# A change to a kernel

A Trainium2 kernel in raw Bass. Each change is traced through the code before it is run; then its result is given, and at the end why.

## The inputs

From the reference program:

~~~python
kernel_name = 'mk_xattn_ffn_d1_seqx_r8_41d876'
~~~

The reference program's inputs, by name, type and shape:

~~~text
x: float32 [4, 256, 256]
ctx_1024: float32 [4, 256, 128]
L0_xattn_in_proj_w: float32 [256, 128]
L0_xattn_conv_w: float32 [256, 4]
L0_xattn_conv_b: float32 [256]
L0_xattn_x_proj_w: float32 [40, 256]
L0_xattn_dt_proj_w: float32 [256, 8]
L0_xattn_dt_proj_b: float32 [256]
L0_xattn_A_log: float32 [256, 16]
L0_xattn_D: float32 [256]
L0_ffn_wg: float32 [8, 256]
L0_ffn_gate_w: float32 [8, 256, 512]
L0_ffn_up_w: float32 [8, 256, 512]
L0_ffn_down_w: float32 [8, 512, 256]
L0_ffn_shared_gate_w: float32 [256, 512]
L0_ffn_shared_up_w: float32 [256, 512]
L0_ffn_shared_down_w: float32 [512, 256]
~~~

## The kernel

This version passes the check below. Parts that the changes do not touch are left out, as marked.

~~~python
from contextlib import ExitStack
import concourse.bass as bass
from concourse import mybir
F32 = mybir.dt.float32
F32R = mybir.dt.float32r
BF16 = mybir.dt.bfloat16
I32 = mybir.dt.int32
ALU = mybir.AluOpType
ACT = mybir.ActivationFunctionType
AX_X = mybir.AxisListType.X
P = 128
B = 4
L = 256
TL = L // P
G = 2
GB = B // G
T = GB * L
TT = T // P
DM = 128
H = 256
KH = H // P
NS = 16
DR = 8
DC = 4
I = 512
E = 8
EPS = 1e-5
IC = I // P
X = E + 1
SLOTS = X * IC
UNITS = NS * KH
PAIR = 2 * IC
MATS = 3
MAT_COLS = KH * I
GATE, UP, DOWN = range(MATS)
SUMS_AHEAD = (2, 1)
BC = 2 * NS
PARTS = 3
XP = PARTS * BC + DR
SEED = 0x5F3759DF
CUTS = (2, 6, 10)
EARLY = 3
LATE = KH
PAIRS = E // 2
assert UNITS == (E // 2) * PAIR and (I // P) * H == MAT_COLS
C_INW = 0
C_TAPS = C_INW + H
C_IDENT = C_TAPS + DC * H
C_RANK = C_IDENT + P
C_SEL = C_RANK + E
C_CONVB = C_SEL + BC + 1
C_DTB = C_CONVB + KH
C_ALOG = C_DTB + KH
C_D = C_ALOG + KH * NS
C_XPW = C_D + KH
C_WG = C_XPW + KH * XP
C_END = C_WG + KH * E
def build(nc, x, ctx_t, params, dt_w, weights, out):
    with ExitStack() as stack:
        def sb(name, shape, dt=F32):
            return stack.enter_context(nc.sbuf_tensor(name, shape, dt))
        def ps(name, shape):
            return stack.enter_context(nc.psum_tensor(name, shape, F32))
        def sem(name):
            return stack.enter_context(nc.semaphore(name))
        w_raw = [sb(f"w_raw{m}", [P, MAT_COLS]) for m in range(MATS)]
        w_hi = [[sb(f"w_hi{i}{m}", [P, MAT_COLS], F32R) for m in range(MATS)] for i in range(2)]
        w_lo = [[sb(f"w_lo{i}{m}", [P, MAT_COLS], F32R) for m in range(MATS)] for i in range(2)]
        par = sb("par", [P, C_END])
        dtw = sb("dtw", [DR, H])
        x_sb = sb("x_sb", [P, B, TL, H])
        ctx_sb = sb("ctx_sb", [P, B, DC - 1 + L])
        sel = sb("sel", [PARTS * BC, BC + 1], BF16)
# ... lines 74 to 93 left out
        yg = sb("yg", [P, KH, T])
        x2 = yg[:, :, :].rearrange("p k t -> p (k t)").rearrange("p (t h) -> p t h", t=TT)
        x2_s = step_ln
        x2_hi = [sb(f"x2_hi{g}", [P, KH, T], F32R) for g in range(G)]
        x2_lo = [sb(f"x2_lo{g}", [P, KH, T], F32R) for g in range(G)]
        stats = sb("stats", [P, TT, 6])
        mv = sb("mv", [P, TT, 2])
        ve = sb("ve", [P, TT])
        yi = sb("yi", [P, TT], I32)
        nr = sb("nr", [P, TT])
        logit = sb("logit", [P, TT, E])
        prob = sb("prob", [P, TT, E])
        pick = sb("pick", [P, TT, E])
        pick2 = sb("pick2", [P, TT, E])
        rest = sb("rest", [P, TT, E])
        small = sb("small", [P, 6, TT])
        wts = [sb(f"wts{g}", [P, TT, E]) for g in range(G)]
        tanh_g = [sb(f"tanh_g{i}", [P, T]) for i in range(2)]
        gated = sb("gated", [P, T])
        hid = [sb(f"hid{i}", [P, T]) for i in range(2)]
        hid_hi = [sb(f"hid_hi{i}", [P, T], F32R) for i in range(2)]
        hid_lo = [sb(f"hid_lo{i}", [P, T], F32R) for i in range(2)]
        in_wk = sb("in_wk", [P, DC, H])
        ident = par[:, C_IDENT:C_IDENT + P]
# ... lines 118 to 125 left out
        ps_up = [ps(f"ps_up{i}", [P, T]) for i in range(2)]
        ps_y = [ps(f"ps_y{i}", [P, TT // 2, H]) for i in range(2)]
        ps_b = ps("ps_b", [P, T])
        ps_c = ps("ps_c", [P, T])
# ... lines 130 to 146 left out
        step_exp_done = sem("step_exp_done")
        step_w_done = sem("step_w_done")
        ln_done = sem("ln_done")
        step_rest_done = sem("step_rest_done")
        step_log_done = sem("step_log_done")
        delta_done = sem("delta_done")
        du_done = sem("du_done")
        z_done = sem("z_done")
        tanh_z_done = sem("tanh_z_done")
        gate2_done = sem("gate2_done")
        gated_z_done = sem("gated_z_done")
        acc_ready = sem("acc_ready")
        yg_done = sem("yg_done")
        yt_done = sem("yt_done")
        x2_done = sem("x2_done")
        x2t_done = sem("x2t_done")
        x2_s_done = sem("x2_s_done")
        x2_hi_done = sem("x2_hi_done")
        x2_lo_done = sem("x2_lo_done")
        logits_done = sem("logits_done")
        shifted = sem("shifted")
        exp_done = sem("exp_done")
        out_stored = sem("out_stored")
        pre_link = sem("pre_link")
        post_link = sem("post_link")
        b_done = sem("b_done")
        c_done = sem("c_done")
        decay_done = sem("decay_done")
        drive_done = [sem(f"drive_done{k}") for k in range(KH)]
        b_taken = sem("b_taken")
        scan_done = sem("scan_done")
        part_done = sem("part_done")
        sum_done = [sem(f"sum_done{k}") for k in range(KH)]
        gu_done = sem("gu_done")
        tanh_done = sem("tanh_done")
        gated_done = sem("gated_done")
        hid_done = sem("hid_done")
        hid_hi_done = sem("hid_hi_done")
        hid_lo_done = sem("hid_lo_done")
        down_done = sem("down_done")
        w_hi_done = sem("w_hi_done")
        split_done = sem("split_done")
        y_taken = sem("y_taken")
        batch_down = sem("batch_down")
        batch_final = sem("batch_final")
        block = stack.enter_context(nc.Block())
        def split_job(r, last):
            at = r % IC
            if at == IC - 1 and last < 1:
                return 2, GATE
            if at < 2 and last < 2:
                return 1, UP + at
            return None
        @block.sync
        def _(sp):
            x_tiles = x.rearrange("b (t p) h -> p b t h", p=P)
            out_tiles = out.rearrange("b (t p) h -> p b t h", p=P)
            pad = DC - 1
            sp.dma_start(par[:, 0:C_IDENT], params[:, 0:C_IDENT]).then_inc(conv_w_in, 16)
            sp.dma_start(ctx_sb[:, 0:GB, pad:], ctx_t[:, 0:GB, :]).then_inc(ctx0_in, 16)
            sp.dma_start(par[:, C_IDENT:], params[:, C_IDENT:]).then_inc(par_in, 16)
            sp.dma_start(dtw[:, :], dt_w).then_inc(par_in, 16)
            sp.dma_start(x_sb[:, 0:GB].rearrange("p b t h -> p (b t) h"),
                         x_tiles[:, 0:GB].rearrange("p b t h -> p (b t) h")).then_inc(x0_in, 16)
            sp.dma_start(ctx_sb[:, GB:B, pad:], ctx_t[:, GB:B, :]).then_inc(rest_in, 16)
            sp.dma_start(x_sb[:, GB:B].rearrange("p b t h -> p (b t) h"),
                         x_tiles[:, GB:B].rearrange("p b t h -> p (b t) h")).then_inc(rest_in, 16)
            def load(n, e, m):
                sp.dma_start(w_raw[m][:, :], weights[e, m]).then_inc(w_in[m], 16)
            for m in range(MATS):
                load(0, 0, m)
            for first, end in ((1, X), (X, G * X)):
                with sp.Fori(first, end) as n:
                    for m in range(MATS):
                        sp.wait_ge(split_done, (n - 1) * MATS + m + 1)
                        load(n, n if first == 1 else n - X, m)
            for b in range(B):
                if b < B - GB:
                    sp.wait_ge(y_taken, (b // GB + 1) * X + 1)
                else:
                    sp.wait_ge(batch_final, b - (B - GB) + 1)
                sp.dma_start(out_tiles[:, b], x_sb[:, b]).then_inc(out_stored, 16)
            sp.wait_ge(out_stored, 16 * B)
        @block.tensor
        def _(pe):
            def convolve(g, halves=range(KH)):
                for k in halves:
                    if g == 0:
                        pe.wait_ge(in_wk_done, k + 1)
                    else:
                        pe.wait_ge(conv_taken, (g - 1) * KH + k + 1)
                    bank = ps_y[k][:, :, :].rearrange("p t h -> p (t h)")
                    for b in range(GB):
                        for j in range(DC):
                            mm = nc.tensor.matmul(bank[:, b * L:(b + 1) * L], in_wk[:, j, k * P:(k + 1) * P],
                                                  ctx_sb[:, g * GB + b, j:j + L], start=(b == 0 and j == 0),
                                                  stop=(j == DC - 1), skip_group_check=True)
                    mm.then_inc(conv_done, 1)
            def x_proj(g, halves=range(KH)):
                if g > 0 and halves[0] == 0:
                    pe.wait_ge(dt_rows_done, g)
                    pe.wait_ge(rows_done, g)
                for k in halves:
                    pe.wait_ge(u_done, g * KH + k + 1)
                    mm = nc.tensor.matmul(ps_up[0][0:XP, :], xp_w[:, k, :], u[g][:, k, :],
                                          start=(k == 0), stop=(k == KH - 1))
                if halves[-1] == KH - 1:
                    mm.then_inc(xdbl_done, 1)
            def dt_proj(g, halves=range(KH)):
                pe.wait_ge(dt_rows_done, g + 1)
                for k in halves:
                    if g > 0:
                        pe.wait_ge(abs_done, (g - 1) * KH + k + 1)
                    nc.tensor.matmul(ps_gate[k][:, :], dtw[:, k * P:(k + 1) * P], dt_rows[:, :],
                                     start=True, stop=True).then_inc(dtp_done, 1)
            def spread(g, n, bank, first, done):
                nc.tensor.matmul(bank[:, :], sel[:, bass.ds(n + first, 1)].to_broadcast([PARTS * BC, P]),
                                 rows[g][:, :], start=True, stop=True).then_inc(done, 1)
            def spread_b(g, n):
                pe.wait_ge(drive_done[1], g * NS + n + 1)
                if g == 0:
                    pe.wait_ge(b_taken, n + 1)
                else:
                    pe.wait_ge(drive_done[0], g * NS + n + 1)
                spread(g, n, ps_b, 0, b_done)
            def spread_c(g, n):
                pe.wait_ge(part_done, g * UNITS + n * KH + 2)
                spread(g, n, ps_c, NS, c_done)
            def sum_init():
                pe.wait_ge(acc_ready, 1)
                nc.tensor.matmul(ps_sum[:, :], ident, u[0][:, 0, :], start=True, stop=True, skip_group_check=True)
            def sum_unit(n, odd):
                pe.wait_ge(part_done, n * KH + 3)
                nc.tensor.matmul(ps_sum[:, :], ident, part_odd[:, :] if odd else part[0][:, :], start=False,
                                 stop=True, skip_group_check=True).then_inc(sum_done[0], 1)
            def states_of_0(first, end):
                with pe.Fori(0, (end - first) // 2) as m:
                    for odd in (1, 0):
                        n = m * 2 + (first + 1 - odd)
                        spread_c(0, n)
                        spread_b(0, n + 1)
                        sum_unit(n - 1, 1 - odd)
            def spreads(g, first, end):
                with pe.Fori(first, end) as n:
                    spread_b(g, n)
                    spread_c(g, n)
            def transpose_y(g):
                pe.wait_ge(yg_done, g + 1)
                for b in range(GB):
                    bank = ps_post[g][b][:, :].rearrange("p (t h) -> p t h", t=TL)
                    for t in range(TL):
                        for k in range(KH):
                            at = b * L + t * P
                            mm = nc.tensor.transpose(bank[:, t, k * P:(k + 1) * P], yg[:, k, at:at + P], ident)
                mm.then_inc(yt_done, 1)
            def transpose_x2(g):
                for t in range(TT):
                    pe.wait_ge(x2_done, g * TT + t + 1)
                    for k in range(KH):
                        at = k * L + t % TL * P
                        mm = nc.tensor.transpose(ps_post[g][t // TL][:, at:at + P], x2[:, t, k * P:(k + 1) * P], ident)
                    if t % TL == TL - 1:
                        mm.then_inc(x2t_done, 1)
            def logits(g):
                for t in range(TT):
                    if t % TL == 0:
                        pe.wait_ge(x2_s_done, g * GB + t // TL + 1)
                    for k in range(KH):
                        mm = nc.tensor.matmul(ps_logits[g][:, t * E:(t + 1) * E], x2_s[:, k, t * P:(t + 1) * P],
                                              wg[:, k, :], start=(t == 0 and k == 0), stop=(k == KH - 1),
                                              skip_group_check=True)
                mm.then_inc(logits_done, 1)
            def gate_up(g, p, r):
                c, at, i = g * SLOTS + p * PAIR + r, r % IC, (r // IC + g) % 2
                if at == 0:
                    pe.wait_ge(split_done, expert(g, p, r) * MATS + UP + 1)
                pe.wait_ge(hid_done, c + 1)
                for bank, m in ((ps_gate[r % 2], GATE), (ps_up[r % 2], UP)):
                    todo = [(w, act, k) for w, act in ((w_hi, x2_hi), (w_lo, x2_hi), (w_hi, x2_lo)) for k in range(KH)]
                    for n, (w, act, k) in enumerate(todo):
                        col = k * I + at * P
                        if isinstance(p, int) and (p, r, m, n) == (0, 0, GATE, 2 * KH):
                            pe.wait_ge(x2_lo_done, g + 1)
                        mm = nc.tensor.matmul(bank[:, :], w[i][m][:, col:col + P], act[g][:, k, :],
                                              start=(n == 0), stop=(n == len(todo) - 1))
                mm.then_inc(gu_done, 1)
            def down(g, p, r):
                c, at, i = g * SLOTS + p * PAIR + r, r % IC, (r // IC + g) % 2
                if at == 0:
                    pe.wait_ge(split_done, expert(g, p, r) * MATS + DOWN + 1)
                    pe.wait_ge(y_taken, expert(g, p, r) + 1)
                pe.wait_ge(hid_lo_done, c + 3)
                for t in range(TT):
                    for n, (h, w) in enumerate(((hid_hi, w_hi), (hid_hi, w_lo), (hid_lo, w_hi))):
                        mm = nc.tensor.matmul(ps_y[t // 2][:, t % 2, :], h[r % 2][:, t * P:(t + 1) * P],
                                              w[i][DOWN][:, at * H:(at + 1) * H],
                                              start=(at == 0 and n == 0 and t % 2 == 0),
                                              stop=(at == IC - 1 and n == 2), skip_group_check=True)
                    if g == G - 1 and isinstance(p, int) and (p, r) == (PAIRS, IC - 1) and t % TL == TL - 1:
                        mm.then_inc(batch_down, 1)
                    elif t == TT - 1:
                        mm.then_inc(down_done, 1)
            def expert(g, p, r):
                return g * X + p * 2 + r // IC
            def pair(g, p, states):
                for r in range(PAIR):
                    ahead = states and r % KH == 1
                    n = EARLY + p * (PAIR // KH) + (r + 1) // KH
                    if ahead:
                        spread_b(1, n)
                    gate_up(g, p, r + 2)
                    if ahead:
                        spread_c(1, n)
                    down(g, p, r)
            pe.wait_ge(setup_pool, 1)
            pe.wait_ge(ctx0_in, 16)
            convolve(0)
            pe.wait_ge(par_in, 32)
            x_proj(0)
            dt_proj(0)
            pe.wait_ge(rest_in, 32)
            convolve(1, [0])
            pe.wait_ge(rows_done, 1)
            pe.wait_ge(setup_pool, 4)
            spreads(0, 0, 1)
            convolve(1, [1])
            spread_b(0, 1)
            sum_init()
            states_of_0(1, CUTS[0] + 1)
            x_proj(1, [0])
            states_of_0(CUTS[0] + 1, CUTS[0] + 3)
            x_proj(1, [1])
            states_of_0(CUTS[0] + 3, CUTS[1] + 1)
            dt_proj(1, [0])
            states_of_0(CUTS[1] + 1, CUTS[1] + 3)
            dt_proj(1, [1])
            states_of_0(CUTS[1] + 3, NS - 1)
            spread_c(0, NS - 1)
            pe.wait_ge(rows_done, G)
            pe.wait_ge(b_taken, NS + 1)
            spread_b(1, 0)
            sum_unit(NS - 2, 0)
            sum_unit(NS - 1, 1)
            spread_c(1, 0)
            pe.wait_ge(abs_done, G * KH)
            transpose_y(0)
            spread_b(1, 1)
            transpose_x2(0)
            spread_c(1, 1)
            spread_b(1, 2)
            logits(0)
            spread_c(1, 2)
            pe.wait_ge(x2_hi_done, 1)
            gate_up(0, 0, 0)
            spreads(1, EARLY, EARLY + 1)
            gate_up(0, 0, 1)
            for g in range(G):
                pair(g, 0, states=g == 0)
                with pe.Fori(1, PAIRS - 1) as p:
                    pair(g, p, states=g == 0)
                for r in range(PAIR):
                    gate_up(g, PAIRS - 1, r + 2)
                    down(g, PAIRS - 1, r)
                    if g == 0 and r == LATE:
                        transpose_y(1)
                    if g == 0 and r == LATE + 4:
                        transpose_x2(1)
                for r in range(IC):
                    if r < 2:
                        gate_up(g, PAIRS, r + 2)
                    elif g + 1 < G:
                        if r == 2:
                            pe.wait_ge(x2_hi_done, g + 2)
                        gate_up(g + 1, 0, r - 2)
                    down(g, PAIRS, r)
                    if g == 0 and r == 1:
                        logits(1)
        @block.scalar
        def _(act):
            def take_conv(g):
                for k in range(KH):
                    act.wait_ge(conv_done, g * KH + k + 1)
                    if g > 0:
                        act.wait_ge(delta_done, (g - 1) * KH + k + 1)
                    bank = ps_y[k][:, :, :].rearrange("p t h -> p (t h)")
                    nc.scalar.activation(conv_h[:, k, :], bank, ACT.Identity, bias=convb[:, k:k + 1], scale=0.5)
                    nc.scalar.activation(tanh_u[:, k, :], bank, ACT.Tanh, bias=convb[:, k:k + 1],
                                         scale=0.5).then_inc(conv_taken, 1)
            def take_z(g):
                act.wait_ge(z_done, g + 1)
                nc.scalar.activation(tanh_z[:, :, :], z[:, :, :], ACT.Tanh, scale=0.5).then_inc(tanh_z_done, 1)
            def take_rows(g):
                act.wait_ge(xdbl_done, g + 1)
                nc.scalar.copy(dt_rows[:, :], ps_up[0][PARTS * BC:XP, :]).then_inc(dt_rows_done, 1)
                nc.scalar.copy(rows[g][:, :], ps_up[0][0:PARTS * BC, :]).then_inc(rows_hi_done, 1)
# ... lines 442 to 454 left out
            def unit_decay(g, n, k):
                v = g * UNITS + n * KH + k
                act.wait_ge(scan_done, v + 1)
                dst = decay[k][:, :, 1:L]
                nc.scalar.activation(dst, delta[g][:, k, :].rearrange("p (b l) -> p b l", b=GB)[:, :, 1:L], ACT.Exp,
                                     scale=a_neg[:, k, bass.ds(n, 1)]).then_inc(decay_done, 1)
            def take_b(n):
                act.wait_ge(b_done, n + 1)
                act.wait_ge(drive_done[0], n + 1)
                nc.scalar.copy(b_row[:, :], ps_b[:, :]).then_inc(b_taken, 1)
            def decays(g, first, end):
                with act.Fori(first, end) as n:
                    if g == 0:
                        take_b(n)
                    act.wait_ge(delta_done, (g + 1) * KH)
                    for k in range(KH):
                        unit_decay(g, n, k)
            def take_x2(g):
                for b in range(GB):
                    act.wait_ge(x2t_done, g * GB + b + 1)
                    nc.scalar.copy(x2_s[:, :, b * L:(b + 1) * L],
                                   ps_post[g][b][:, :].rearrange("p (k l) -> p k l", k=KH)).then_inc(x2_s_done, 1)
                act.wait_ge(x2_s_done, (g + 1) * GB)
                nc.scalar.copy(x2_hi[g][:, :, :], x2_s[:, :, :]).then_inc(x2_hi_done, 1)
            def router_exp(g):
                act.wait_ge(shifted, g + 1)
                nc.scalar.activation(prob[:, :, :], logit[:, :, :], ACT.Exp).then_inc(exp_done, 1)
            def split_hi(n, i, m):
                act.wait_ge(w_in[m], (n + 1) * 16)
                if not (isinstance(n, int) and n < 2):
                    if m == DOWN:
                        act.wait_ge(down_done, (n - 1) * IC + 2)
                    else:
                        act.wait_ge(gu_done, (n - 1) * IC)
                nc.scalar.copy(w_hi[i][m][:, :], w_raw[m][:, :]).then_inc(w_hi_done, 1)
            def gate_tanh(g, q, r):
                act.wait_ge(gu_done, g * SLOTS + q + 1)
                nc.scalar.activation(tanh_g[r % 2][:, :], ps_gate[r % 2][:, :], ACT.Tanh, scale=0.5).then_inc(tanh_done, 1)
            def round_hid(g, q, r):
                c = g * SLOTS + q
                act.wait_ge(hid_done, c + 3)
                act.wait_ge(down_done, c + 1)
                nc.scalar.copy(hid_hi[r % 2][:, :], hid[r % 2][:, :]).then_inc(hid_hi_done, 1)
            def slot(g, p, r, last=0, units=False):
                gate_tanh(g, p * PAIR + r, r)
                if units:
                    unit_decay(1, EARLY + p * (PAIR // KH) + r // KH, r % KH)
                if split_job(r, last):
                    ahead, m = split_job(r, last)
                    split_hi(g * X + p * 2 + r // IC + ahead, (r // IC + ahead + g) % 2, m)
                round_hid(g, p * PAIR + r, r)
            act.wait_ge(par_in, 32)
            nc.scalar.activation(a_neg[:, :, :], par[:, C_ALOG:C_D].rearrange("p (k n) -> p k n", k=KH),
# ... lines 508 to 532 left out
            for g in range(G):
                for r in range(PAIR):
                    slot(g, 0, r, units=g == 0)
                with act.Fori(1, PAIRS - 1) as p:
                    for r in range(PAIR):
                        slot(g, p, r, units=g == 0)
                for r in range(PAIR):
                    slot(g, PAIRS - 1, r, last=g * (r // IC), units=g == 0 and r < LATE)
                for r in range(IC):
                    slot(g, PAIRS, r, last=2 * g)
                    if g == 0 and r == 0:
                        take_x2(1)
# ... lines 545 to 547 left out
        def _(pool):
# ... lines 549 to 553 left out
            for k in range(KH):
                pool.sem_inc(sum_done[k], SUMS_AHEAD[k])
                pool.sem_inc(drive_done[k], 1)
            pool.sem_inc(hid_lo_done, 2)
            def start_sum(g):
                pool.wait_ge(xdbl_done, g + 1)
                pool.wait_ge(du_done, (g + 1) * KH)
                nc.gpsimd.tensor_tensor(u[g][:, :, :], u[g][:, :, :], d_skip.unsqueeze(2).to_broadcast([P, KH, T]),
                                        ALU.mult).then_inc(acc_ready, 1)
                pool.wait_ge(acc_ready, g + 1)
            def first_drive(n):
                pool.wait_ge(b_taken, n + 2)
                pool.wait_ge(scan_done, n * KH + 1)
                nc.gpsimd.tensor_tensor(drive[0][:, :], du[0][:, 0, :], b_row[:, :], ALU.mult).then_inc(drive_done[0], 1)
            def add_unit(g, n, k):
                pool.wait_ge(part_done, g * UNITS + n * KH + k + 3)
                pool.wait_ge(sum_done[k], g * NS + n + SUMS_AHEAD[k])
                nc.gpsimd.tensor_tensor(u[g][:, k, :], u[g][:, k, :], part[k][:, :], ALU.add).then_inc(sum_done[k], 1)
            def states_of_0(first, end):
                with pool.Fori(first, end) as n:
                    first_drive(n + 1)
                    add_unit(0, n, 1)
            def sums(g, first, end):
                with pool.Fori(first, end) as n:
                    for k in range(KH):
                        add_unit(g, n, k)
            def split_lo(n, i, m):
                pool.wait_ge(w_hi_done, n * MATS + m + 1)
                nc.gpsimd.tensor_tensor(w_lo[i][m][:, :], w_raw[m][:, :], w_hi[i][m][:, :].bitcast(F32),
                                        ALU.subtract).then_inc(split_done, 1)
            def rest_hid(g, q, r):
                pool.wait_ge(hid_hi_done, g * SLOTS + q + 1)
                nc.gpsimd.tensor_tensor(hid_lo[r % 2][:, :], hid[r % 2][:, :], hid_hi[r % 2][:, :].bitcast(F32),
                                        ALU.subtract).then_inc(hid_lo_done, 1)
            def pre_gate_1():
                pool.wait_ge(tanh_z_done, 2)
                nc.gpsimd.tensor_tensor(tanh_z[:, :, :], tanh_z[:, :, :], z[:, :, :], ALU.mult).then_inc(gated_z_done, 1)
                pool.wait_ge(gated_z_done, 1)
                nc.gpsimd.tensor_tensor(gate2[1][:, :, :], tanh_z[:, :, :], z[:, :, :], ALU.add).then_inc(gate2_done, 1)
            def rest_x2(g):
                pool.wait_ge(x2_hi_done, g + 1)
                nc.gpsimd.tensor_tensor(x2_lo[g][:, :, :], x2_s[:, :, :], x2_hi[g][:, :, :].bitcast(F32),
                                        ALU.subtract).then_inc(x2_lo_done, 1)
            def slot(g, p, r, last=0, units=False):
                rest_hid(g, p * PAIR + r, r)
                if split_job(r, last):
                    ahead, m = split_job(r, last)
                    split_lo(g * X + p * 2 + r // IC + ahead, (r // IC + ahead + g) % 2, m)
                if units:
                    add_unit(1, EARLY + p * (PAIR // KH) + r // KH, r % KH)
            split_lo(0, 0, GATE)
            split_lo(0, 0, UP)
            pool.wait_ge(du_done, 1)
            first_drive(0)
            start_sum(0)
            states_of_0(0, CUTS[2] - 1)
            split_lo(0, 0, DOWN)
            split_lo(1, 1, GATE)
            states_of_0(CUTS[2] - 1, NS - 1)
            add_unit(0, NS - 1, 1)
            start_sum(1)
            pre_gate_1()
            sums(1, 0, 1)
            rest_x2(0)
            sums(1, 1, EARLY)
            for g in range(G):
                for r in range(PAIR):
                    slot(g, 0, r, units=g == 0)
                with pool.Fori(1, PAIRS - 1) as p:
                    for r in range(PAIR):
                        slot(g, p, r, units=g == 0)
                for r in range(PAIR):
                    slot(g, PAIRS - 1, r, last=g * (r // IC), units=g == 0 and r < LATE)
                for r in range(IC):
                    slot(g, PAIRS, r, last=2 * g)
                    if g == 0 and r == 0:
                        rest_x2(1)
        @block.vector
        def _(dve):
            links = {}
            def link(ins, chain):
                links[chain.name] = links.get(chain.name, 0) + 1
                ins.then_inc(chain, 1)
                dve.wait_ge(chain, links[chain.name])
            def pre(ins):
                link(ins, pre_link)
            def post(ins):
                link(ins, post_link)
            def rsqrt(step):
                y = yi[:, :].bitcast(F32)
                step(nc.vector.tensor_scalar(ve[:, :], mv[:, :, 1], EPS, None, ALU.add))
                step(nc.vector.tensor_scalar(yi[:, :], ve[:, :].bitcast(I32), 1, None, ALU.logical_shift_right))
                step(nc.vector.tensor_scalar(yi[:, :], yi[:, :], -1.0, float(SEED), ALU.mult, ALU.add))
                for _ in range(3):
                    step(nc.vector.scalar_tensor_tensor(out=nr[:, :], in0=y, scalar=-0.5, in1=y, op0=ALU.mult,
                                                        op1=ALU.mult))
                    step(nc.vector.tensor_tensor(nr[:, :], nr[:, :], ve[:, :], ALU.mult))
                    step(nc.vector.scalar_tensor_tensor(out=y, in0=nr[:, :], scalar=1.5, in1=y, op0=ALU.add,
                                                        op1=ALU.mult))
            def moments(g, step):
                for t in range(TT):
                    ins = nc.vector.bn_stats(stats[:, t, :], x_sb[:, g * GB + t // TL, t % TL, :])
                step(ins)
                for t in range(TT):
                    ins = nc.vector.bn_aggr(mv[:, t, :], stats[:, t, :])
                step(ins)
            def normed(g, dst, tile_done=None):
                for t in range(TT):
                    ins = nc.vector.tensor_scalar(dst(t), x_sb[:, g * GB + t // TL, t % TL, :], mv[:, t, 0:1],
                                                  yi[:, t:t + 1].bitcast(F32), ALU.subtract, ALU.mult)
                    if tile_done is not None:
                        ins.then_inc(tile_done, 1)
                return ins
            def pre_norm(g):
                if g > 0:
                    dve.wait_ge(gate2_done, g)
                normed(g, lambda t: z[:, t % TL, (t // TL) * L:(t // TL + 1) * L]).then_inc(z_done, 1)
            def pre_u(g):
                for k in range(KH):
                    dve.wait_ge(conv_taken, g * KH + k + 1)
                    nc.vector.scalar_tensor_tensor(out=u[g][:, k, :], in0=tanh_u[:, k, :], scalar=1.0,
                                                   in1=conv_h[:, k, :], op0=ALU.add, op1=ALU.mult).then_inc(u_done, 1)
            def pre_gate(g):
                dve.wait_ge(tanh_z_done, g + 1)
                nc.vector.scalar_tensor_tensor(out=gate2[g][:, :, :], in0=tanh_z[:, :, :], scalar=1.0,
                                               in1=z[:, :, :], op0=ALU.add, op1=ALU.mult).then_inc(gate2_done, 1)
            def pre_rows(g):
                a, b, c = (slice(n * BC, (n + 1) * BC) for n in range(PARTS))
                dve.wait_ge(rows_hi_done, g + 1)
                nc.vector.tensor_tensor(row_rest[c, :], ps_up[0][c, :], rows[g][c, :], ALU.subtract)
                pre(nc.vector.tensor_tensor(rows[g][b, :], ps_up[0][b, :], rows[g][b, :], ALU.subtract))
                pre(nc.vector.tensor_copy(row_mid[c, :], row_rest[c, :]))
                nc.vector.tensor_tensor(rows[g][c, :], row_rest[c, :], row_mid[c, :],
                                        ALU.subtract).then_inc(rows_done, 1)
            def halves(g):
                return [(k, g * KH + k + 1) for k in range(KH)]
            def pre_rest(g):
                for k, count in halves(g):
                    dve.wait_ge(step_exp_done, count)
                    nc.vector.tensor_scalar(step_w[:, k, :], step_e[:, k, :], 1.0, None, ALU.add).then_inc(step_w_done, 1)
                for k, count in halves(g):
                    dve.wait_ge(step_w_done, count)
                    nc.vector.scalar_tensor_tensor(out=step_e[:, k, :], in0=step_w[:, k, :], scalar=-1.0,
                                                   in1=step_e[:, k, :], op0=ALU.add,
                                                   op1=ALU.subtract).then_inc(step_rest_done, 1)
            def pre_step(g):
                for k, count in halves(g):
                    dve.wait_ge(step_rest_done, count)
                    dve.wait_ge(ln_done, count)
                    nc.vector.tensor_tensor(step_e[:, k, :], step_ln[:, k, :], step_e[:, k, :],
                                            ALU.subtract).then_inc(step_log_done, 1)
                for k, count in halves(g):
                    dve.wait_ge(step_log_done, count)
# ... lines 707 to 712 left out
            def unit_drive(g, n, k):
                if g == 0:
                    dve.wait_ge(b_taken, n + 2)
                else:
                    dve.wait_ge(b_done, NS + n + 1)
                dve.wait_ge(scan_done, g * UNITS + n * KH + k + 1)
                nc.vector.tensor_tensor(drive[k][:, :], du[g][:, k, :], ps_b[:, :], ALU.mult).then_inc(drive_done[k], 1)
            def unit_scan(g, n, k):
                v = g * UNITS + n * KH + k
                dve.wait_ge(drive_done[k], g * NS + n + 2)
                dve.wait_ge(decay_done, v + 1)
                dve.wait_ge(part_done, v + 1)
                nc.vector.tensor_tensor_scan(state[k][:, :], decay[k][:, :, :].rearrange("p b l -> p (b l)"),
                                             drive[k][:, :], 0.0, ALU.mult, ALU.add).then_inc(scan_done, 1)
            def unit_part(g, n, k, odd=0):
                dve.wait_ge(c_done, g * NS + n + 1)
                dve.wait_ge(scan_done, g * UNITS + n * KH + k + 3)
                dve.wait_ge(sum_done[k], g * NS + n + (1 if g == 0 else SUMS_AHEAD[k]))
                dst = part_odd if odd and k == 0 else part[k]
                nc.vector.tensor_tensor(dst[:, :], state[k][:, :], ps_c[:, :], ALU.mult).then_inc(part_done, 1)
            def units_of_0(first, end):
                dve.wait_ge(du_done, KH)
                with dve.Fori(0, (end - first) // 2) as m:
                    for odd in range(2):
                        n = m * 2 + (first + odd)
                        unit_drive(0, n, 1)
                        for k in range(KH):
                            unit_scan(0, n, k)
                        for k in range(KH):
                            unit_part(0, n, k, odd)
            def units_of_1(first, end):
                dve.wait_ge(du_done, G * KH)
                with dve.Fori(first, end) as n:
                    for step in (unit_drive, unit_scan, unit_part):
                        for k in range(KH):
                            step(1, n, k)
            def post_gate(g):
                dve.wait_ge(gate2_done, g + 1)
                for k in range(KH):
                    dve.wait_ge(sum_done[k], (g + 1) * NS + SUMS_AHEAD[k])
                    y = ps_sum[:, :] if (g, k) == (0, 0) else u[g][:, k, :]
                    ins = nc.vector.scalar_tensor_tensor(out=yg[:, k, :], in0=y, scalar=0.5, in1=gate2[g][:, k, :],
                                                         op0=ALU.mult, op1=ALU.mult)
                ins.then_inc(yg_done, 1)
            def post_add(g):
                dve.wait_ge(yt_done, g + 1)
                for b in range(GB):
                    xb = x_sb[:, g * GB + b].rearrange("p t h -> p (t h)")
                    ins = nc.vector.tensor_tensor(xb, xb, ps_post[g][b][:, :], ALU.add)
                post(ins)
            def post_norm(g):
                normed(g, lambda t: x2[:, t, :], x2_done)
            def wide(ap):
                return ap.unsqueeze(2).to_broadcast([P, TT, E])
            ranks = rank.unsqueeze(1).to_broadcast([P, TT, E])
            top, total, first, second, mark, share = (small[:, n, :] for n in range(6))
            def route_exp(g):
                dve.wait_ge(logits_done, g + 1)
                lg = ps_logits[g][:, 0:TT * E].rearrange("p (t e) -> p t e", t=TT)
                post(nc.vector.tensor_reduce(top, lg, AX_X, ALU.max))
                nc.vector.tensor_tensor(logit[:, :, :], lg, wide(top), ALU.subtract).then_inc(shifted, 1)
            def route_first(g):
                dve.wait_ge(exp_done, g + 1)
                post(nc.vector.tensor_reduce(total, prob[:, :, :], AX_X, ALU.add))
                post(nc.vector.reciprocal(total, total))
                post(nc.vector.tensor_tensor(prob[:, :, :], prob[:, :, :], wide(total), ALU.mult))
                post(nc.vector.tensor_reduce(first, prob[:, :, :], AX_X, ALU.max))
                post(nc.vector.tensor_tensor(pick[:, :, :], prob[:, :, :], wide(first), ALU.is_equal))
                post(nc.vector.tensor_tensor(pick[:, :, :], pick[:, :, :], ranks, ALU.mult))
                post(nc.vector.tensor_reduce(mark, pick[:, :, :], AX_X, ALU.max))
                post(nc.vector.tensor_tensor(pick[:, :, :], ranks, wide(mark), ALU.is_equal))
            def route_second(g):
                post(nc.vector.scalar_tensor_tensor(out=rest[:, :, :], in0=pick[:, :, :], scalar=-2.0,
                                                    in1=prob[:, :, :], op0=ALU.mult, op1=ALU.add))
                post(nc.vector.tensor_reduce(second, rest[:, :, :], AX_X, ALU.max))
                post(nc.vector.tensor_tensor(pick2[:, :, :], rest[:, :, :], wide(second), ALU.is_equal))
                post(nc.vector.tensor_tensor(pick2[:, :, :], pick2[:, :, :], ranks, ALU.mult))
                post(nc.vector.tensor_reduce(mark, pick2[:, :, :], AX_X, ALU.max))
                post(nc.vector.tensor_tensor(pick2[:, :, :], ranks, wide(mark), ALU.is_equal))
            def route_weights(g):
                post(nc.vector.tensor_tensor(share, first, second, ALU.add))
                post(nc.vector.tensor_scalar(share, share, 2.0, None, ALU.mult))
                post(nc.vector.reciprocal(share, share))
                post(nc.vector.tensor_tensor(pick[:, :, :], pick[:, :, :], pick2[:, :, :], ALU.add))
                post(nc.vector.tensor_tensor(pick[:, :, :], pick[:, :, :], prob[:, :, :], ALU.mult))
                post(nc.vector.tensor_tensor(wts[g][:, :, :], pick[:, :, :], wide(share), ALU.mult))
            def gate_mul(g, q, r):
                dve.wait_ge(tanh_done, g * SLOTS + q + 1)
                dve.wait_ge(hid_done, g * SLOTS + q + 2)
                nc.vector.scalar_tensor_tensor(out=gated[:, :], in0=tanh_g[r % 2][:, :], scalar=1.0,
                                               in1=ps_gate[r % 2][:, :], op0=ALU.add, op1=ALU.mult).then_inc(gated_done, 1)
            def up_mul(g, q, r):
                dve.wait_ge(gated_done, g * SLOTS + q + 1)
                dve.wait_ge(hid_lo_done, g * SLOTS + q + 1)
                nc.vector.tensor_tensor(hid[r % 2][:, :], gated[:, :], ps_up[r % 2][:, :], ALU.mult).then_inc(hid_done, 1)
            def add_expert(g, e):
                dve.wait_ge(down_done, g * SLOTS + e * IC + IC + 2)
                add_tiles(g, e, range(TT)).then_inc(y_taken, 1)
            def add_tiles(g, e, tiles):
                for t in tiles:
                    weight = 0.5 if isinstance(e, int) and e == E else wts[g][:, t, bass.ds(e, 1)]
                    xt = x_sb[:, g * GB + t // TL, t % TL, :]
                    ins = nc.vector.scalar_tensor_tensor(out=xt, in0=ps_y[t // 2][:, t % 2, :], scalar=weight,
                                                         in1=xt, op0=ALU.mult, op1=ALU.add)
                return ins
            def slot(g, p, r, units=False):
                unit = (1, EARLY + p * (PAIR // KH) + r // KH, r % KH)
                gate_mul(g, p * PAIR + r, r)
                if r % IC == 1:
                    if isinstance(p, int) and p == 0 and r == 1:
                        if g > 0:
                            add_expert(g - 1, E)
                    else:
                        add_expert(g, p * 2 + r // IC - 1)
                if units:
                    unit_drive(*unit)
                up_mul(g, p * PAIR + r, r)
                if units:
                    unit_scan(*unit)
                    unit_part(*unit)
# ... lines 833 to 841 left out
            nc.vector.tensor_scalar(a_neg[:, :, :], a_neg[:, :, :], -1.0, None, ALU.mult).then_inc(setup_dve, 1)
            for s, n in ((hid_done, 2), (down_done, 2), (scan_done, 2), (part_done, 2), (y_taken, 1)):
                dve.sem_inc(s, n)
            dve.wait_ge(x0_in, 16)
# ... lines 846 to 866 left out
            post_gate(0)
            dve.wait_ge(du_done, G * KH)
            for step in (unit_drive, unit_scan):
                for k in range(KH):
                    step(1, 0, k)
            post_add(0)
            moments(0, post)
            rsqrt(post)
            post_norm(0)
            for k in range(KH):
                unit_part(1, 0, k)
            units_of_1(1, EARLY)
            route_exp(0)
            for g in range(G):
                for r in range(PAIR):
                    slot(g, 0, r, units=g == 0)
                    if g == 0 and r == 0:
                        route_first(0)
                    if r == 1:
                        route_second(g)
                    if r == 2:
                        route_weights(g)
                with dve.Fori(1, PAIRS - 1) as p:
                    for r in range(PAIR):
                        slot(g, p, r, units=g == 0)
                for r in range(PAIR):
                    slot(g, PAIRS - 1, r, units=g == 0 and r < LATE)
                    if g == 0 and r == LATE:
                        post_gate(1)
                    if g == 0 and r == LATE + 1:
                        post_add(1)
                    if g == 0 and r == LATE + 2:
                        moments(1, post)
                    if g == 0 and r == LATE + 3:
                        rsqrt(post)
                    if g == 0 and r == LATE + 4:
                        post_norm(1)
                for r in range(IC):
                    slot(g, PAIRS, r)
                    if g == 0 and r == 2:
                        route_exp(1)
                    if g == 0 and r == 3:
                        route_first(1)
            for b in range(GB):
                dve.wait_ge(batch_down, b + 1)
                add_tiles(G - 1, E, range(b * TL, (b + 1) * TL)).then_inc(batch_final, 1)
def kernel(x, ctx_1024, L0_xattn_in_proj_w, L0_xattn_conv_w, L0_xattn_conv_b, L0_xattn_x_proj_w,
           L0_xattn_dt_proj_w, L0_xattn_dt_proj_b, L0_xattn_A_log, L0_xattn_D, L0_ffn_wg, L0_ffn_gate_w,
           L0_ffn_up_w, L0_ffn_down_w, L0_ffn_shared_gate_w, L0_ffn_shared_up_w, L0_ffn_shared_down_w):
    import numpy as np
    import concourse.bacc as bacc
    from concourse.bass_utils import run_bass_kernel_spmd
    def halves(a):
        a = np.asarray(a).reshape(-1, P, int(np.prod(np.shape(a)[1:], dtype=int)))
        return a.transpose(1, 0, 2).reshape(P, -1)
    xp = np.asarray(L0_xattn_x_proj_w).T
    xp = np.concatenate([xp[:, DR:]] * PARTS + [xp[:, :DR]], axis=1)
    sel = np.zeros((P, BC + 1), np.float32)
    sel[:PARTS * BC, :BC] = np.tile(np.eye(BC, dtype=np.float32), (PARTS, 1))
    params = np.concatenate([
        np.asarray(L0_xattn_in_proj_w).T, np.tile(np.asarray(L0_xattn_conv_w).T.reshape(1, -1), (P, 1)),
        np.eye(P, dtype=np.float32),
        np.tile(np.arange(E, 0, -1, dtype=np.float32), (P, 1)), sel,
        halves(L0_xattn_conv_b), halves(L0_xattn_dt_proj_b), halves(L0_xattn_A_log),
        halves(L0_xattn_D), halves(xp), halves(np.asarray(L0_ffn_wg).T)], axis=1)
    gate = np.concatenate([np.asarray(L0_ffn_gate_w), np.asarray(L0_ffn_shared_gate_w)[None]])
    up = np.concatenate([np.asarray(L0_ffn_up_w), np.asarray(L0_ffn_shared_up_w)[None]])
    down = np.concatenate([np.asarray(L0_ffn_down_w), np.asarray(L0_ffn_shared_down_w)[None]])
    weights = np.stack([np.stack([halves(gate[e]), halves(up[e]), halves(down[e])]) for e in range(X)])
    arrays = {
        "x": np.ascontiguousarray(x),
        "ctx_t": np.ascontiguousarray(np.asarray(ctx_1024).transpose(2, 0, 1)),
        "params": np.ascontiguousarray(params),
        "dt_w": np.ascontiguousarray(np.asarray(L0_xattn_dt_proj_w).T),
        "weights": np.ascontiguousarray(weights),
    }
    nc = bacc.Bacc("TRN2", target_bir_lowering=False, num_devices=1)
    args = [nc.dram_tensor(name, a.shape, mybir.dt.from_np(a.dtype), kind="ExternalInput").ap()
            for name, a in arrays.items()]
    args.append(nc.dram_tensor("out", (B, L, H), F32, kind="ExternalOutput").ap())
    build(nc, *args)
    result = run_bass_kernel_spmd(nc, [arrays], core_ids=[0])
    return result.results[0]["out"]
~~~

## The check

Each version is built for the chip and then run in the instruction-level simulator with its race detector on. The run must end, and the outputs must be finite and agree with the reference within bounds. A version can fail by a data race, a semaphore race, a deadlock, NaN or inf, wrong values, a read of memory that it has not written, or a refusal by the build. The simulator fills memory that was never written with NaN and refuses most reads of bytes that still belong to an earlier tile.

## Change 1, to the kernel above

~~~diff
--- before.py
+++ after.py
@@ -307,15 +307,16 @@
                         mm = nc.tensor.transpose(ps_post[g][t // TL][:, at:at + P], x2[:, t, k * P:(k + 1) * P], ident)
                     if t % TL == TL - 1:
                         mm.then_inc(x2t_done, 1)
-            def logits(g):
-                for t in range(TT):
+            def logits(g, tiles=range(TT)):
+                for t in tiles:
                     if t % TL == 0:
                         pe.wait_ge(x2_s_done, g * GB + t // TL + 1)
                     for k in range(KH):
                         mm = nc.tensor.matmul(ps_logits[g][:, t * E:(t + 1) * E], x2_s[:, k, t * P:(t + 1) * P],
                                               wg[:, k, :], start=(t == 0 and k == 0), stop=(k == KH - 1),
                                               skip_group_check=True)
-                mm.then_inc(logits_done, 1)
+                if t == TT - 1:
+                    mm.then_inc(logits_done, 1)
             def gate_up(g, p, r):
                 c, at, i = g * SLOTS + p * PAIR + r, r % IC, (r // IC + g) % 2
                 if at == 0:
@@ -335,17 +336,26 @@
                 if at == 0:
                     pe.wait_ge(split_done, expert(g, p, r) * MATS + DOWN + 1)
                     pe.wait_ge(y_taken, expert(g, p, r) + 1)
-                pe.wait_ge(hid_lo_done, c + 3)
-                for t in range(TT):
-                    for n, (h, w) in enumerate(((hid_hi, w_hi), (hid_hi, w_lo), (hid_lo, w_hi))):
+                final = g == G - 1 and isinstance(p, int) and (p, r) == (PAIRS, IC - 1)
+                passes = list(enumerate(((hid_hi, w_hi), (hid_hi, w_lo), (hid_lo, w_hi))))
+                if final:
+                    pe.wait_ge(hid_hi_done, c + 1)
+                    steps = [(t, passes[:2]) for t in range(TT)] + [(t, passes[2:]) for t in range(TT)]
+                else:
+                    pe.wait_ge(hid_lo_done, c + 3)
+                    steps = [(t, passes) for t in range(TT)]
+                for m, (t, todo) in enumerate(steps):
+                    if final and m == TT:
+                        pe.wait_ge(hid_lo_done, c + 3)
+                    for n, (h, w) in todo:
                         mm = nc.tensor.matmul(ps_y[t // 2][:, t % 2, :], h[r % 2][:, t * P:(t + 1) * P],
                                               w[i][DOWN][:, at * H:(at + 1) * H],
                                               start=(at == 0 and n == 0 and t % 2 == 0),
                                               stop=(at == IC - 1 and n == 2), skip_group_check=True)
-                    if g == G - 1 and isinstance(p, int) and (p, r) == (PAIRS, IC - 1) and t % TL == TL - 1:
+                    if final and m >= TT and t % TL == TL - 1:
                         mm.then_inc(batch_down, 1)
-                    elif t == TT - 1:
-                        mm.then_inc(down_done, 1)
+                if not final:
+                    mm.then_inc(down_done, 1)
             def expert(g, p, r):
                 return g * X + p * 2 + r // IC
             def pair(g, p, states):
@@ -393,8 +403,9 @@
             spread_b(1, 1)
             transpose_x2(0)
             spread_c(1, 1)
+            logits(0, range(TL))
             spread_b(1, 2)
-            logits(0)
+            logits(0, range(TL, TT))
             spread_c(1, 2)
             pe.wait_ge(x2_hi_done, 1)
             gate_up(0, 0, 0)
@@ -595,7 +606,8 @@
                 nc.gpsimd.tensor_tensor(x2_lo[g][:, :, :], x2_s[:, :, :], x2_hi[g][:, :, :].bitcast(F32),
                                         ALU.subtract).then_inc(x2_lo_done, 1)
             def slot(g, p, r, last=0, units=False):
-                rest_hid(g, p * PAIR + r, r)
+                if not (isinstance(p, int) and (g, p, r) == (G - 1, PAIRS, IC - 1)):
+                    rest_hid(g, p * PAIR + r, r)
                 if split_job(r, last):
                     ahead, m = split_job(r, last)
                     split_lo(g * X + p * 2 + r // IC + ahead, (r // IC + ahead + g) % 2, m)
@@ -907,6 +919,10 @@
                         route_exp(1)
                     if g == 0 and r == 3:
                         route_first(1)
+            dve.wait_ge(hid_hi_done, G * SLOTS)
+            r = (SLOTS - 1) % 2
+            nc.vector.tensor_tensor(hid_lo[r][:, :], hid[r][:, :], hid_hi[r][:, :].bitcast(F32),
+                                    ALU.subtract).then_inc(hid_lo_done, 1)
             for b in range(GB):
                 dve.wait_ge(batch_down, b + 1)
                 add_tiles(G - 1, E, range(b * TL, (b + 1) * TL)).then_inc(batch_final, 1)
~~~

### Trace

1. The hunks in order.
   - (a) `logits` gains `tiles`, and `logits_done` now fires only when `t == TT - 1`. It touches `ps_logits[g]` and `x2_s`.
   - (b) `down` splits the final slot into two sweeps: hi passes after `hid_hi_done`, then the lo pass after `hid_lo_done`. It touches `ps_y`, `batch_down` and `down_done`.
   - (c) The PE stream calls `logits(0, range(TL))` before `spread_b(1, 2)` and the rest after it.
   - (d) Pool's `slot` skips `rest_hid` for (g, p, r) = (1, 4, 3).
   - (e) DVE gains a wait on `hid_hi_done`, a subtract into `hid_lo[1]` and an increment of `hid_lo_done`.

2. Constants. X = 9, IC = 4, SLOTS = 36, G*SLOTS = 72, TT = 4, TL = 2. The slots run c = 0..71, and the last group's are c = 68, 69, 70, 71 for r = 0..3.

3. Hunk (a). `logits(0, range(0, 2))` runs t = 0, 1: at t = 0 it waits `x2_s_done >= 1`, and `start` is true only for (t, k) = (0, 0). The second call, t = 2, 3, waits for 2 and starts nothing. At t = 3 `mm.then_inc(logits_done, 1)` fires once. `logits(1)` keeps the default range, so it also fires once. Do the matmuls between disturb the bits? `spread_b(1, 2)` writes `ps_b`, a separate PSUM tensor from that of `ps_logits[0]`. The Trainium skill's PSUM page limits a `first_mm` clear to the bank that holds its output, so the logits columns keep their state.

4. Hunk (c). Can the earlier wait for `x2_s_done` block PE before b(1, 2) is issued? `x2_s` comes from ACT's `take_x2(0)`, which needs `x2t_done` from `transpose_x2(0)`, already issued. ACT's order around `take_x2(0)` is left out. Units from EARLY = 3 upward are decayed in `slot`, so ACT can precede it with at most decay n = 2. That decay at k = 1 has v = 32 + 4 + 1 = 37 and waits `scan_done >= 38`, which is 36 scans after the initial 2, ending with unit (1, 1) k = 1. That scan uses b(1, 1), and its earlier part uses c(1, 0); both are issued earlier on PE. The printed lines show no cycle.

5. Hunk (b), the final slot, c = 71. `steps` holds t = 0..3 with n = 0, 1, then t = 0..3 with n = 2. at = 3, so `start` is false throughout; `stop` is true at n = 2 only. `batch_down` fires at m = 5 (t = 1) and m = 7 (t = 3): two increments, matching DVE's waits for 1 and 2. Other slots run `steps` of four entries with all three passes and one `down_done` at the end, as the old `elif t == TT - 1` gave. In the final slot the old code gave no `down_done`, and neither does the new one. The first sweep reads `hid_hi[1]` after `hid_hi_done >= 72`, the count after round_hid of slot 71. Those bytes are ready.

6. Hunk (e), operands. `hid[1]`, `hid_hi[1]` and `hid_lo[1]` are SBUF tensors [128, 512] starting at the same partition, a form that Pool used before. `r = 71 % 2 = 1` is the right slot. `hid[1]` was written by DVE's `up_mul` of slot 71. ACT's round_hid(71) waits `hid_done >= c + 3` = 74, which is 2 initial plus 72, so waiting for its `hid_hi_done` orders that write as well. Does PE still read the old `hid_lo[1]`? Its last reader is down(69). round_hid(71) waits `down_done >= 72`, which is 2 initial plus slots 0..69. That write-after-read is closed.

7. Totals for `hid_lo_done`. Pool adds 2 initially and then one for each slot 0..70, giving 73; DVE adds one, giving 74. The final PE wait is `c + 3` = 74, and it is met only by all of them. So there is no hang.

8. The semaphore now has two incrementing engines. Question: is DVE's increment ordered after Pool's `rest_hid` for slot 70? Pool's increments for 0..69 bring the count to 72; the next is either Pool's slot 70 or DVE's slot 71. PE's down(70) waits `hid_lo_done >= 70 + 3` = 73, so whichever comes first meets it.

9. Following the main gates of DVE's subtract:
   - `dve.wait_ge(hid_hi_done, 72)`: ACT's round_hid(71).
   - round_hid(71) waits `hid_done >= 74` (DVE) and `down_done >= 72` (PE down(69)).
   - down(69) waits `hid_lo_done >= 72`: Pool slots 0..69, not 70.
   - DVE's `up_mul(71)` waits `hid_lo_done >= 71 + 1` = 72: again Pool slots up to 69.
   - ACT's `gate_tanh` of slot 71 waits `gu_done >= 72`. PE's gate_up(71) is issued at r = 1, before down(69), and waits `hid_done >= 72`.
   
   None of these waits for Pool's slot 70. Pool's slot 70 itself waits only `hid_hi_done >= 71`, and nothing downstream of it precedes the DVE subtract. Pool and DVE are separate streams, as the Trainium skill's architecture page says: engines run in parallel and synchronize only through semaphores.

10. The consequence. If Pool's slot 70 subtract is slow, ACT can complete round_hid(71), DVE subtracts and raises the count to 73, and PE's down(70) passes its wait while `hid_lo[0]` is still being written by Pool. Even where Pool in fact finishes first, the wait for 73 can be met by either of two unordered increments. In the old code Pool alone made every increment, in order, so each count named one subtract.

11. Remaining neighbours. In the tail, Pool's skip in hunk (d) tests `isinstance(p, int)`, and (1, 4, 3) occurs once, in the last `range(IC)` loop; with last = 2 `split_job` returns None, so Pool ends there. DVE's later `add_tiles` reads `ps_y` behind `batch_down`. Nothing else is disturbed.

12. Weighing. Most of the change closes: the hi sweep, the split logits, the totals and the buffer reuse. The one open place is `hid_lo_done`: PE's wait for 73 can be satisfied by Pool's slot 70 or DVE's slot 71, which nothing orders. That lack of order exists on every schedule, so a race detector should flag it whether or not the timing is unlucky. The possible early read of `hid_lo[0]` follows from the same defect and is secondary. The forecast is a semaphore race on `hid_lo_done`.

Verdict before the run: it fails with a semaphore race (chance of passing: 5 in 100).

### Result

The version failed with a semaphore race.

~~~text
SemaphoreRace: DVE (I-5059) increments semaphore 161:hid_lo_done from 73 to 74 and is not ordered after PE (I-2139)'s wait for it >= 73, which can be met by Pool (I-3553) (incremented it to 73) and also by this update: on hardware the wait may pass after either.
~~~

## Trying a fix

Steps 8 to 10 found it: DVE I-5059 is slot 71's subtract, PE I-2139 the wait of 73 in `down` for slot 70, Pool I-3553 slot 70's subtract. DVE's increment must be ordered after that Pool increment; a wait for `hid_lo_done` at 73 on DVE supplies this.

~~~diff
--- before.py
+++ after.py
@@ -921,4 +921,5 @@
                         route_first(1)
             dve.wait_ge(hid_hi_done, G * SLOTS)
+            dve.wait_ge(hid_lo_done, G * SLOTS + 1)
             r = (SLOTS - 1) % 2
             nc.vector.tensor_tensor(hid_lo[r][:, :], hid[r][:, :], hid_hi[r][:, :].bitcast(F32),
~~~

Pool alone brings `hid_lo_done` to 2 + 71 = 73, so the new wait names slot 70's subtract. DVE's increment to 74 then follows every increment that PE's wait counted. Pool's slot 70 needs only `hid_hi_done` at 71, already implied by 72, so no cycle appears. The PE wait for 74 still has its full count. A fault hidden in the split logits or the two sweeps remains possible, but step 3 and step 5 hold. Chance of passing: 93 in 100.

The patched version passed the check.

The run confirms that the message is gone and the outputs agree, with no deadlock; the patched version was not run on a chip. The patch removes the fault but adds more order than needed: DVE's subtract writes `hid_lo[1]`, yet now waits for Pool's slot 70 subtract into `hid_lo[0]`. That overlap is given up, though the subtract stays on DVE. Hunks (a) to (c) were not tested alone.

## Why change 1 failed

The rule is the race detector's: an increment that a wait for at least a count did not count is safe when it is ordered after that wait, or after the increments that the wait counted. Before the change Pool made every increment of `hid_lo_done` in slot order, so each count named one subtract.

By the code a chip could be harmed (not run): if DVE's increment came first, `down` of slot 70 could read `hid_lo[0]` before Pool had finished it.

The trace in hindsight. The forecast was right, and by the true cause. Steps 8 and 9 decided it, and they hold: the wait for 73 against the gates of 72 on DVE's path. Step 4 rested partly on the left-out ACT lines around `take_x2(0)`; the patched version keeps that order and ran to its end, so the doubt about a deadlock is settled in the simulator. Step 3 also rested on a left-out line, the one that places `ps_logits`: that `ps_logits[0]` shares no bank with `ps_b` cannot be read from the printed code, and only the passing run speaks for it. The secondary fault of step 10, the early read of `hid_lo[0]`, is closed too, since DVE cannot increment before Pool has brought the count to 73.

To carry over. When one increment of a counted semaphore moves to another engine, check each wait that does not count the moved increment but that it could help to meet: the moved increment must be ordered after that wait or after the increments that the wait counts, or have its own semaphore.
